# A change to a kernel

A Trainium2 kernel in Tile for eight cores. Each change is traced through the code before it is run; then its result is given, and at the end why.

## The reference

~~~python
import numpy as np
import jax
import jax.numpy as jnp
def _softmax(x, axis=-1):
    return jax.nn.softmax(x, axis=axis)
def _gelu(x):
    return jax.nn.gelu(x, approximate=True)
def _silu(x):
    return jax.nn.silu(x)
def _sigmoid(x):
    return jax.nn.sigmoid(x)
def _layernorm(x, axis=-1, eps=1e-05):
    m = jnp.mean(x, axis=axis, keepdims=True)
    v = jnp.var(x, axis=axis, keepdims=True)
    return (x - m) / jnp.sqrt(v + eps)
def _scatter_add(tgt, idx, src, axis=0):
    return tgt.at[idx].add(src)
def _segment_sum(src, seg, n):
    return jax.ops.segment_sum(src, seg, n)
kernel_name = 'mk_adj_preln_d4_adj_r2_e48ccd'
def setup_float32(seed: int=0):
    np.random.seed(seed)
    _w = jnp.asarray
    def _rec_inputs():
        import jax
        import jax.numpy as jnp
        _gk = jax.random.key(0)
        x = -0.0005207 + 1.001 * jax.random.normal(jax.random.fold_in(_gk, 1), (4096, 128), jnp.float32)
        _a = jax.random.bernoulli(jax.random.fold_in(_gk, 2), 0.000976562, (4096, 4096))
        _a = jnp.logical_or(_a, jnp.swapaxes(_a, -1, -2))
        _a = jnp.logical_or(_a, jnp.eye(4096, dtype=bool))
        _af = _a.astype(jnp.float32)
        _af = _af * jax.random.uniform(jax.random.fold_in(_gk, 3), (4096, 4096), jnp.float32, 0.05, 1)
        adj = _af
        return (x, adj)
    x, adj = _rec_inputs()
    def _L0_gnn_setup():
        import jax, jax.numpy as jnp
        import numpy as np
        N = 8192
        IN_DIM = 128
        OUT_DIM = 128
        def _message(X, A, W):
            deg = jnp.sum(A, axis=1, keepdims=True)
            A_norm = A / jnp.where(deg > 0, deg, 1.0)
            return A_norm @ X @ W
        key = jax.random.key(0)
        k1, k2, k3, k4 = jax.random.split(key, 4)
        X = jax.random.normal(k1, (N, IN_DIM), dtype=jnp.float32)
        A = jax.random.uniform(k2, (N, N), dtype=jnp.float32)
        W_in = jax.random.normal(k3, (IN_DIM, OUT_DIM), dtype=jnp.float32) / np.sqrt(IN_DIM)
        W_out = jax.random.normal(k4, (IN_DIM, OUT_DIM), dtype=jnp.float32) / np.sqrt(IN_DIM)
        return {'X': X, 'A': A, 'W_in': W_in, 'W_out': W_out}
    _L0_gnn_all = _L0_gnn_setup()
    _L0_gnn_in = {k: v for k, v in _L0_gnn_all.items() if k in ('W_in', 'W_out')}
    del _L0_gnn_all
    def _L1_gnn_setup():
        import jax, jax.numpy as jnp
        import numpy as np
        N, E, D = (4096, 4096, 128)
        key = jax.random.key(0)
        k1, k2 = jax.random.split(key)
        X = jax.random.normal(k1, (N, D), dtype=jnp.float32)
        H = jax.random.uniform(k2, (N, E), dtype=jnp.float32)
        return {'X': X, 'H': H}
    _L1_gnn_all = _L1_gnn_setup()
    _L1_gnn_in = {k: v for k, v in _L1_gnn_all.items() if k in ()}
    del _L1_gnn_all
    def _L2_gnn_setup():
        import jax, jax.numpy as jnp
        import numpy as np
        N = 8192
        F_IN = 128
        F_OUT = 128
        key = jax.random.key(0)
        k1, k2, k3 = jax.random.split(key, 3)
        x = jax.random.normal(k1, (N, F_IN), dtype=jnp.float32)
        adj = jax.random.uniform(k2, (N, N), dtype=jnp.float32)
        stdv = 1.0 / np.sqrt(F_OUT)
        w = jax.random.uniform(k3, (2 * F_IN, F_OUT), dtype=jnp.float32, minval=-stdv, maxval=stdv)
        return {'input': x, 'adj': adj, 'weight': w}
    _L2_gnn_all = _L2_gnn_setup()
    _L2_gnn_in = {k: v for k, v in _L2_gnn_all.items() if k in ('weight',)}
    del _L2_gnn_all
    def _L3_gnn_setup():
        import jax, jax.numpy as jnp
        import numpy as np
        N = 8192
        U = 128
        AVG_DEGREE = 32
        key = jax.random.key(0)
        kx, ka, kw = jax.random.split(key, 3)
        x = jax.random.normal(kx, (N, U), dtype=jnp.float32)
        adj = (jax.random.uniform(ka, (N, N)) < AVG_DEGREE / N).astype(jnp.float32)
        W = jax.random.normal(kw, (U, U), dtype=jnp.float32) * 0.05
        b = jnp.zeros((U,), dtype=jnp.float32)
        return {'x': x, 'adj': adj, 'W': W, 'b': b}
    _L3_gnn_all = _L3_gnn_setup()
    _L3_gnn_in = {k: v for k, v in _L3_gnn_all.items() if k in ('W', 'b')}
    del _L3_gnn_all
    return {'x': x, 'adj': adj, 'L0_gnn_W_in': _L0_gnn_in['W_in'], 'L0_gnn_W_out': _L0_gnn_in['W_out'], 'L2_gnn_weight': _L2_gnn_in['weight'], 'L3_gnn_W': _L3_gnn_in['W'], 'L3_gnn_b': _L3_gnn_in['b']}
def reference_float32(x, adj, L0_gnn_W_in, L0_gnn_W_out, L2_gnn_weight, L3_gnn_W, L3_gnn_b):
    import jax
    import jax.numpy as jnp
    def _L0_gnn_ref(X, A, W_in, W_out):
        import jax, jax.numpy as jnp
        import numpy as np
        N = 8192
        IN_DIM = 128
        OUT_DIM = 128
        def _message(X, A, W):
            deg = jnp.sum(A, axis=1, keepdims=True)
            A_norm = A / jnp.where(deg > 0, deg, 1.0)
            return A_norm @ X @ W
        X_in = _message(X, A, W_in)
        X_out = _message(X, A.T, W_out)
        return X_in + X_out
    def _L1_gnn_ref(X, H):
        import jax, jax.numpy as jnp
        import numpy as np
        N, E, D = (4096, 4096, 128)
        msg = jnp.matmul(H.T, X)
        inv_deg = 1.0 / H.sum(axis=0)
        inv_deg = jnp.where(jnp.isinf(inv_deg), 0.0, inv_deg)
        return msg * inv_deg[:, None]
    def _L2_gnn_ref(input, adj, weight):
        import jax, jax.numpy as jnp
        import numpy as np
        N = 8192
        F_IN = 128
        F_OUT = 128
        support = adj @ input
        h = jnp.concatenate([input, support], axis=1)
        return h @ weight
    def _L3_gnn_ref(x, adj, W, b):
        import jax, jax.numpy as jnp
        import numpy as np
        N = 8192
        U = 128
        AVG_DEGREE = 32
        adj = jax.lax.stop_gradient(adj)
        neigh1 = adj @ x
        x1 = jax.nn.swish(neigh1 @ W + b)
        neigh2 = adj @ x1
        x2 = jax.nn.swish(neigh2 @ W + b)
        return x2
    h = jnp.maximum(_layernorm(x, axis=-1), 0.0)
    x = x + _L0_gnn_ref(h, adj, L0_gnn_W_in, L0_gnn_W_out)
    h = jnp.maximum(_layernorm(x, axis=-1), 0.0)
    x = x + _L1_gnn_ref(h, adj)
    h = jnp.maximum(_layernorm(x, axis=-1), 0.0)
    x = x + _L2_gnn_ref(h, adj, L2_gnn_weight)
    h = jnp.maximum(_layernorm(x, axis=-1), 0.0)
    x = x + _L3_gnn_ref(h, adj, L3_gnn_W, L3_gnn_b)
    return x
_drawn_inputs = setup_float32
def setup_float32(seed=0):
    import zlib
    import numpy as np
    out = dict(_drawn_inputs(seed))
    spreads = {'L3_gnn_b': (0.0, 0.1)}
    factors = {}
    for name, (base, spread) in spreads.items():
        noise = np.random.default_rng([zlib.crc32(name.encode()), seed]).standard_normal(out[name].shape)
        drawn = base * np.exp(spread * noise) if base else spread * noise
        out[name] = jnp.asarray(drawn.astype(out[name].dtype))
    for name, factor in factors.items():
        out[name] = (out[name] * factor).astype(out[name].dtype)
    return out
def setup_inputs():
    return {k: jnp.asarray(v).astype(jnp.bfloat16) for k, v in setup_float32(0).items()}
def reference(**inputs):
    out = reference_float32(**{k: v.astype(jnp.float32) for k, v in inputs.items()})
    return jax.tree.map(lambda v: v.astype(jnp.bfloat16), out)
~~~

## The kernel

This version passes the check below.

~~~python
from concourse import mybir
from concourse.masks import make_identity
BF = mybir.dt.bfloat16
F32 = mybir.dt.float32
ALU = mybir.AluOpType
ACT = mybir.ActivationFunctionType
CORES = ("core_a", "core_b", "hbm")
G = [list(range(8))]
EPS = 1e-5
def input_shard_spec():
    return {"x": (CORES, None), "adj": (CORES, None)}
def kernel(tc, ins, outs):
    nc = tc.nc
    x, adj, out = ins["x"], ins["adj"], outs[0]
    from contextlib import ExitStack
    with ExitStack() as ctx:
        sb = ctx.enter_context(tc.sbuf_pool(name="sb", bufs=1))
        wk = ctx.enter_context(tc.sbuf_pool(name="wk", bufs=3))
        ps = ctx.enter_context(tc.psum_pool(name="ps", bufs=1))
        A0 = [sb.tile([128, 512], BF, name=f"A0_{b}") for b in range(4)]
        A = [None] + [sb.tile([128, 4, 512], BF, name=f"A{s}") for s in range(1, 8)]
        AT = [sb.tile([128, 2, 512], BF, name=f"AT{j}") for j in range(14)]
        S7 = sb.tile([128, 16, 128], BF, name="S7")
        AT7 = sb.tile([128, 2, 512, 2], BF, name="BT")
        xs = sb.tile([128, 4, 128], BF, name="xs")
        wio = sb.tile([128, 256], BF, name="wio")
        wa = sb.tile([128, 128], BF, name="wa")
        wb = sb.tile([128, 128], BF, name="wb")
        w3 = sb.tile([128, 128], BF, name="w3")
        b3 = sb.tile([128, 128], BF, name="b3")
        bb = sb.tile([128, 128], BF, name="bb")
        ones = sb.tile([128, 128], BF, name="ones")
        ftp = [sb.tile([128, 2, 128], BF, name=f"ftp{h}") for h in range(2)]
        ident = sb.tile([128, 128], BF, name="ident")
        ctx.enter_context(tc.manual_schedule(engines={mybir.EngineType.PE, mybir.EngineType.DVE, mybir.EngineType.Activation, mybir.EngineType.SP, mybir.EngineType.Pool}))
        nc.scalar.preload_act_table(ACT.Sqrt)
        make_identity(nc, ident[:])
        nc.sync.dma_start(out=xs[:], in_=x.rearrange("(p b) f -> p b f", b=4))
        av = adj.rearrange("(p b) j -> p b j", b=4)
        for b in range(4):
            nc.sync.dma_start(out=A0[b][:], in_=av[:, b, 0:512])
            if b == 1:
                nc.sync.dma_start(out=wio[:, 0:128], in_=ins["L0_gnn_W_in"][:, :])
                nc.sync.dma_start(out=wio[:, 128:256], in_=ins["L0_gnn_W_out"][:, :])
        for s in range(1, 8):
            nc.sync.dma_start(out=A[s][:], in_=av[:, :, s * 512:(s + 1) * 512])
        nc.sync.dma_start(out=S7[:], in_=adj.rearrange("(a g) (s k r) -> s k a g r", g=16, s=8, k=4)[7])
        nc.gpsimd.memset(b3[:], 0.0)
        nc.gpsimd.memset(ones[:], 1.0)
        for h in range(2):
            nc.gpsimd.memset(ftp[h][:], 0.0)
        warm = sb.tile([128, 512], BF, name="warm")
        nc.vector.memset(warm[:], 0.0)
        def bank(tag, bufs, shape=(128, 512), dt=F32):
            return ps.tile(list(shape), dt, name=tag, tag=tag, bufs=bufs)
        def keep_warm(n, cols=512):
            dump = bank("misc", 2)
            for _ in range(n):
                nc.tensor.matmul(dump[:, 0:cols], warm[:, 0:128], warm[:, 0:cols], start=True, stop=True)
        keep_warm(5)
        gall = sb.tile([128, 8, 516], BF, name="gall")
        rs0 = [sb.tile([128, 8, 258], BF, name=f"rs0_{h}") for h in range(2)]
        rs1 = [sb.tile([128, 8, 128], BF, name=f"rs1_{c}") for c in range(4)]
        h2a = [sb.tile([128, 8, 128], BF, name=f"h2a_{c}") for c in range(4)]
        h3a = [sb.tile([128, 8, 128], BF, name=f"h3a_{c}") for c in range(4)]
        x1a = [sb.tile([128, 8, 128], BF, name=f"x1a_{c}") for c in range(4)]
        fin = [sb.tile([128, 8, 256], BF, name=f"fin_{c}") for c in range(5)]
        bufs = [gall, *rs0, *rs1, *h2a, *h3a, *x1a, *fin]
        nsem = len(bufs)
        gi = sb.tile([128, 4, 129], BF, name="gi")
        go = sb.tile([128, 4, 129], BF, name="go")
        snd0 = [sb.tile([128, 8, 2, 129], BF, name=f"snd0_{h}") for h in range(2)]
        snd1 = [sb.tile([128, 8, 128], BF, name=f"snd1_{c}") for c in range(4)]
        h1 = [sb.tile([128, 128], BF, name=f"h1_{b}") for b in range(4)]
        h2 = [sb.tile([128, 128], BF, name=f"h2_{c}") for c in range(4)]
        h2T = [sb.tile([128, 128], BF, name=f"h2T_{c}") for c in range(4)]
        h3 = [sb.tile([128, 128], BF, name=f"h3_{c}") for c in range(4)]
        x1s = [sb.tile([128, 128], BF, name=f"x1s_{c}") for c in range(4)]
        xo = [sb.tile([128, 2, 128], BF, name=f"xo_{c}") for c in range(5)]
        xp = [sb.tile([128, 128], F32, name=f"xp_{b}") for b in range(4)]
        x1 = [sb.tile([128, 128], F32, name=f"x1_{b}") for b in range(4)]
        x2 = [sb.tile([128, 128], F32, name=f"x2_{b}") for b in range(4)]
        x3p = [sb.tile([128, 2, 128], F32, name=f"x3_{h}") for h in range(2)]
        x3 = [x3p[b // 2][:, b % 2, :] for b in range(4)]
        eps = sb.tile([128, 1], F32, name="eps")
        nc.vector.memset(eps[:], EPS)
        def layernorm_relu(dst, src):
            st = wk.tile([128, 6], F32, name="st", bufs=4)
            mv = wk.tile([128, 2], F32, name="mv", bufs=4)
            rstd = wk.tile([128, 1], F32, name="rstd", bufs=4)
            r = wk.tile([128, 128], F32, name="r", bufs=4)
            def variance():
                nc.vector.bn_aggr(mv[:], st[:])
                nc.scalar.activation(rstd[:], mv[:, 1:2], ACT.Sqrt, bias=eps[:])
            return [lambda: nc.vector.bn_stats(st[:], src),
                    variance,
                    lambda: nc.vector.tensor_scalar(r[:], src, mv[:, 0:1], 0.0, ALU.subtract, ALU.max),
                    lambda: nc.vector.reciprocal(rstd[:], rstd[:]),
                    lambda: nc.vector.tensor_scalar(dst, r[:], rstd[:], None, ALU.mult)]
        def weave(first, second=(), lag=0):
            first, second = list(first), list(second)
            for i in range(max(len(first), lag + len(second))):
                if i < len(first):
                    first[i]()
                if 0 <= i - lag < len(second):
                    second[i - lag]()
        h0 = sb.tile([128, 4, 128], BF, name="h0")
        h0T = sb.tile([128, 4, 128], BF, name="h0T")
        nc.vector.memset(gi[:, :, 128:129], 1.0)
        nc.vector.memset(go[:, :, 128:129], 1.0)
        st0 = wk.tile([128, 4, 6], F32, name="st0", bufs=1)
        mv0 = wk.tile([128, 4, 2], F32, name="mv0", bufs=1)
        rs = wk.tile([128, 4], F32, name="rs", bufs=1)
        nm = wk.tile([128, 2], F32, name="nm", bufs=1)
        r0 = wk.tile([128, 2, 128], F32, name="r0", bufs=1)
        for b in range(4):
            nc.vector.bn_stats(st0[:, b, :], xs[:, b, :])
        for b in range(4):
            nc.vector.bn_aggr(mv0[:, b, :], st0[:, b, :])
        nc.scalar.activation(rs[:], mv0[:, :, 1:2].rearrange("p b o -> p (b o)"), ACT.Sqrt, bias=eps[:])
        for b in range(2):
            nc.vector.tensor_scalar(r0[:, b, :], xs[:, b, :], mv0[:, b, 0:1], 0.0, ALU.subtract, ALU.max)
        nc.vector.reciprocal(rs[:], rs[:])
        nc.vector.scalar_tensor_tensor(nm[:], mv0[:, 2:4, 0:1].rearrange("p b o -> p (b o)"), -1.0, rs[:, 2:4], ALU.mult, ALU.mult)
        for b in range(2):
            nc.vector.tensor_scalar(h0[:, b, :], r0[:, b, :], rs[:, b:b + 1], None, ALU.mult)
        for b in range(2, 4):
            nc.scalar.activation(h0[:, b, :], xs[:, b, :], ACT.Relu, bias=nm[:, b - 2:b - 1], scale=rs[:, b:b + 1])
        def tile_of(s, bq, b):
            return A[s][:, b, bq:512:4] if s else A0[b][:, bq:512:4]
        def project(h):
            pt = bank("misc", 2, (128, 256), BF)
            for k in range(2):
                nc.tensor.transpose(pt[:, k * 128:(k + 1) * 128], h0[:, 2 * h + k, :], ident[:])
            nc.vector.tensor_copy(h0T[:, 2 * h:2 * h + 2, :], pt[:].rearrange("p (b f) -> p b f", b=2))
        def project2(h):
            pg = bank("med", 2)
            for k in range(2):
                nc.tensor.matmul(pg[:, k * 256:(k + 1) * 256], h0T[:, 2 * h + k, :], wio[:], start=True, stop=True)
            v = pg[:].rearrange("p (k w f) -> p k w f", k=2, w=2)
            nc.vector.tensor_copy(go[:, 2 * h:2 * h + 2, 0:128], v[:, :, 1, :])
            nc.scalar.copy(gi[:, 2 * h:2 * h + 2, 0:128], v[:, :, 0, :])
        with tc.collective(replica_groups=G, shared_outs=[t[:] for t in bufs], sems=nsem) as cc:
            sem = dict(zip([id(t) for t in bufs], cc.sems))
            def bcast(dst, src, part=slice(0, 128), **how):
                inc = cc.remote_dma_broadcast_einops(dst[part, :, :], src, remote_sem=sem[id(dst)], **how)
                cc.wait_inc(sem[id(dst)], inc, acquire=[dst[:]])
            AG = dict(repeat="R p f -> S p R f")
            A2A = dict(rearrange="R p S f -> S p R f")
            def partials(s, hb):
                pc = bank("med", 2, (128, 2, 129))
                for bb in range(2):
                    for b in range(4):
                        nc.tensor.matmul(pc[:, bb, :], tile_of(s, 2 * hb + bb, b), go[:, b, :], start=b == 0, stop=b == 3)
                if s == 7 and hb == 1:
                    nc.scalar.copy(snd0[hb][:, s, :, :], pc[:])
                else:
                    nc.vector.tensor_copy(snd0[hb][:, s, :, :], pc[:])
            def transposes(s, hb, eng):
                tp = bank("big", 4, (128, 2, 512), BF)
                for bb in range(2):
                    for b in range(4):
                        nc.tensor.transpose(tp[:, bb, b * 128:(b + 1) * 128], tile_of(s, 2 * hb + bb, b), ident[:])
                if eng == "v":
                    nc.vector.tensor_copy(AT[2 * s + hb][:], tp[:])
                else:
                    nc.scalar.copy(AT[2 * s + hb][:], tp[:])
            tp0 = [bank("big", 4, (128, 2, 512), BF) for _ in range(2)]
            for b in range(4):
                for bq in range(4):
                    nc.tensor.transpose(tp0[bq // 2][:, bq % 2, b * 128:(b + 1) * 128], tile_of(0, bq, b), ident[:])
            project(0)
            project(1)
            project2(0)
            project2(1)
            for hb in range(2):
                nc.scalar.copy(AT[hb][:], tp0[hb][:])
            transposes(1, 0, "s")
            transposes(1, 1, "s")
            bcast(gall, gi[:].rearrange("p b f -> p (b f)"), **AG)
            for s in range(8):
                if s > 5:
                    transposes(2, s - 6, "s")
                for hb in range(2):
                    partials(s, hb)
            for hb in range(2):
                bcast(rs0[hb], snd0[hb][:].rearrange("p s b f -> p s (b f)"), **A2A)
            def at(j):
                return AT[j // 2][:, j % 2, :] if j < 28 else AT7[:, j // 2 - 14, :, j % 2]
            def transposes7(h):
                i = S7[:].rearrange("p g r -> p (g r)").bitcast(F32).rearrange("p (g c h) -> p h g c", g=16, h=2)[:, h]
                o = AT7[:, h].rearrange("p n w -> p (n w)").bitcast(F32).rearrange("p (b a k) -> p k b a", b=4, k=4)
                nc.vector.transpose(o, i)
            rsum = sb.tile([128, 4, 129], F32, name="rsum")
            d0 = sb.tile([128, 4], F32, name="d0")
            inv0 = sb.tile([128, 4], F32, name="inv0")
            inv1 = sb.tile([128, 4], F32, name="inv1")
            z = sb.tile([128, 4], F32, name="z")
            def l0_sum(h):
                t4 = wk.tile([128, 4, 258], BF, name="t4", bufs=2)
                t2 = wk.tile([128, 2, 258], BF, name="t2", bufs=2)
                return [lambda: nc.vector.tensor_add(t4[:], rs0[h][:, 0:4, :], rs0[h][:, 4:8, :]),
                        lambda: nc.vector.tensor_add(t2[:], t4[:, 0:2, :], t4[:, 2:4, :]),
                        lambda: nc.vector.tensor_add(rsum[:, 2 * h:2 * h + 2, :].rearrange("p b f -> p (b f)"), t2[:, 0, :], t2[:, 1, :])]
            def l1_degrees():
                degc = rsum[:, :, 128:129].rearrange("p b o -> p (b o)")
                nc.gpsimd.tensor_scalar(z[:], degc, 0.0, None, ALU.is_equal)
                nc.gpsimd.tensor_add(inv1[:], degc, z[:])
                nc.vector.reciprocal(inv1[:], inv1[:])
                nc.gpsimd.tensor_scalar(z[:], z[:], -1.0, 1.0, ALU.mult, ALU.add)
                nc.gpsimd.tensor_mul(inv1[:], inv1[:], z[:])
            for i in range(8):
                transposes(3 + i // 2, i % 2, "s" if i % 2 else "v")
                if i in (2, 4):
                    transposes7(i // 2 - 1)
            nc.scalar.dma_start(out=wa[:], in_=ins["L2_gnn_weight"][0:128, :])
            nc.scalar.dma_start(out=wb[:], in_=ins["L2_gnn_weight"][128:256, :])
            nc.scalar.dma_start(out=w3[:], in_=ins["L3_gnn_W"][:, :])
            nc.scalar.dma_start(out=b3[0:1, :], in_=ins["L3_gnn_b"][None, :])
            nc.scalar.dma_start(out=bb[:], in_=ins["L3_gnn_b"][None, :].to_broadcast([128, 128]))
            def l0_degrees(h):
                degc = rsum[:, 2 * h:2 * h + 2, 128:129].rearrange("p b o -> p (b o)")
                return [lambda: nc.vector.scalar_tensor_tensor(d0[:, 2 * h:2 * h + 2], degc, 0.0, degc, ALU.is_le, ALU.max),
                        lambda: nc.vector.reciprocal(inv0[:, 2 * h:2 * h + 2], d0[:, 2 * h:2 * h + 2])]
            def l0_x(b):
                nc.gpsimd.tensor_scalar(xp[b][:], rsum[:, b, 0:128], inv0[:, b:b + 1], None, ALU.mult)
                nc.gpsimd.tensor_add(xp[b][:], xp[b][:], xs[:, b, :])
            acc = []
            rd = [wk.tile([128, 1], F32, name="rd", bufs=4) for _ in range(4)]
            rd1 = [wk.tile([128, 1], F32, name="rd1", bufs=4) for _ in range(4)]
            for b in range(4):
                acc.append(bank("big", 4, (128, 129)) if b < 2 else bank("med", 2, (128, 129)))
                for j in range(32):
                    nc.tensor.matmul(acc[b][:], at(j)[:, b * 128:(b + 1) * 128], gall[:, j // 4, (j % 4) * 129:(j % 4 + 1) * 129],
                                     start=j == 0, stop=j == 31)
            def row_degree(b):
                deg = acc[b][:, 128:129]
                return [lambda: nc.vector.tensor_scalar(rd1[b][:], deg, 0.0, None, ALU.is_le),
                        lambda: nc.vector.scalar_tensor_tensor(rd[b][:], deg, 1.0, rd1[b][:], ALU.mult, ALU.max),
                        lambda: nc.vector.reciprocal(rd[b][:], rd[b][:])]
            def l0_chain(b):
                return [lambda: nc.vector.scalar_tensor_tensor(x1[b][:], acc[b][:, 0:128], rd[b][:], xp[b][:], ALU.mult, ALU.add),
                        *layernorm_relu(h1[b][:], x1[b][:])]
            x0 = [lambda: nc.vector.scalar_tensor_tensor(xp[0][:], rsum[:, 0, 0:128], inv0[:, 0:1], xs[:, 0, :], ALU.mult, ALU.add)]
            steps = {**{f"p{h}": l0_sum(h) for h in range(2)}, **{f"g{h}": l0_degrees(h) for h in range(2)}, "x0": x0,
                     **{f"r{b}": row_degree(b) for b in range(4)}, **{f"c{b}": l0_chain(b) for b in range(4)},
                     "x1": [lambda: l0_x(1)], "x2": [lambda: l0_x(2), lambda: l0_x(3)]}
            for k in ("p0 p0 p0 p1 g0 r0 g0 x1 r0 p1 r0 x0 p1 c0 g1 r1 c0 g1 x2 x2 r1 c0 r1 c0 c1 c0 c1 c0 c1 r2 c1 r2 c1 r2 c1 "
                      "c2 c2 c2 r3 c2 r3 c2 r3 c2 c3 c3 c3 c3 c3 c3").split():
                steps[k].pop(0)()
            l1_degrees()
            def l1_mm(pbs, c, b):
                for s in range(8):
                    nc.tensor.matmul(pbs[s // 4][:, s % 4 * 128:(s % 4 + 1) * 128], tile_of(s, c, b), h1[b][:],
                                     start=b == 0 and s % 4 == 0, stop=b == 3, skip_group_check=True)
            def l1_send(pbs, c):
                for hs in range(2):
                    dst = snd1[c][:, hs * 4:hs * 4 + 4, :]
                    src = pbs[hs][:].rearrange("p (s f) -> p s f", s=4)
                    if hs == 0 and c != 2:
                        nc.vector.tensor_copy(dst, src)
                    else:
                        nc.scalar.copy(dst, src)
                bcast(rs1[c], snd1[c][:], **A2A)
            def l1_sum(c):
                sm = bank("misc", 2, (128, 128))
                for r in range(8):
                    nc.tensor.matmul(sm[:], ident[:], rs1[c][:, r, :], start=r == 0, stop=r == 7)
                return [lambda: nc.vector.scalar_tensor_tensor(x2[c][:], sm[:], inv1[:, c:c + 1], x1[c][:], ALU.mult, ALU.add),
                        *layernorm_relu(h2[c][:], x2[c][:]),
                        lambda: bcast(h2a[c], h2[c][:], **AG)]
            def l1_sum_vector(c):
                u4 = wk.tile([128, 4, 128], BF, name="u4", bufs=1)
                u2 = wk.tile([128, 2, 128], BF, name="u2", bufs=1)
                u1 = wk.tile([128, 128], F32, name="u1", bufs=1)
                return [lambda: nc.vector.tensor_add(u4[:], rs1[c][:, 0:4, :], rs1[c][:, 4:8, :]),
                        lambda: nc.vector.tensor_add(u2[:], u4[:, 0:2, :], u4[:, 2:4, :]),
                        lambda: nc.vector.tensor_add(u1[:], u2[:, 0, :], u2[:, 1, :]),
                        lambda: nc.vector.scalar_tensor_tensor(x2[c][:], u1[:], inv1[:, c:c + 1], x1[c][:], ALU.mult, ALU.add),
                        *layernorm_relu(h2[c][:], x2[c][:]),
                        lambda: bcast(h2a[c], h2[c][:], **AG)]
            def l2_own(c):
                tr = bank("med", 2, (128, 128), BF)
                nc.tensor.transpose(tr[:], h2[c][:], ident[:])
                nc.scalar.copy(h2T[c][:], tr[:])
            ROWS = [(128, slice(0, 128), slice(b, b + 1)) for b in range(4)]
            class Pass:
                def __init__(self, src, pieces, evac):
                    self.pieces = pieces
                    self.F = [bank("big", 4, (128, bs.stop - bs.start, w)) for w, _, bs in pieces]
                    self.done = [0] * len(pieces)
                    self.src = src
                    self.evac = evac
                    self.ft = [None] * len(pieces)
                def run(self, i, *cs, part=range(8)):
                    w, rows, bs = self.pieces[i]
                    for c in cs:
                        for r in part:
                            j = 4 * r + c
                            rhs = at(j).rearrange("q (b p) -> q b p", b=4)[:, bs, rows]
                            nc.tensor.matmul(self.F[i][:], self.src[c][:, r, :], rhs,
                                             start=self.done[i] == 0, stop=self.done[i] == 31)
                            self.done[i] += 1
                    if self.done[i] == 32 and w < 128:
                        self.ft[i] = ftp[bs.start // 2]
                        nc.vector.tensor_copy(self.ft[i][:, :, rows], self.F[i][:])
                    elif self.done[i] == 32:
                        self.ft[i] = wk.tile([128, bs.stop - bs.start, w], BF, name=f"ft{w}_{bs.stop - bs.start}", bufs=4)
                        if self.evac == "s":
                            nc.scalar.copy(self.ft[i][:], self.F[i][:])
                        elif self.evac == "g":
                            nc.gpsimd.tensor_copy(self.ft[i][:], self.F[i][:])
                        else:
                            nc.vector.tensor_copy(self.ft[i][:], self.F[i][:])
            pbs = {c: [bank("big", 4) for _ in range(2)] for c in range(2)}
            for b in range(3):
                for c in range(2):
                    l1_mm(pbs[c], c, b)
            for c in range(2):
                l1_mm(pbs[c], c, 3)
                l1_send(pbs[c], c)
            pb2 = [bank("big", 4) for _ in range(2)]
            for b in range(4):
                l1_mm(pb2, 2, b)
            l1_send(pb2, 2)
            weave(l1_sum_vector(0))
            pb3 = [bank("big", 4) for _ in range(2)]
            for b in range(2):
                l1_mm(pb3, 3, b)
            sum1 = l1_sum(1)
            for b in range(2, 4):
                l1_mm(pb3, 3, b)
            l1_send(pb3, 3)
            sum2 = l1_sum(2)
            weave(sum1, sum2, 3)
            l2 = Pass(h2a, ROWS, "s")
            l2_pn = {}
            def l2_mm(b):
                l2_pn[b] = bank("med", 2, (128, 128))
                nc.tensor.matmul(l2_pn[b][:], h2T[b][:], wa[:], start=True, stop=False)
                nc.tensor.matmul(l2_pn[b][:], l2.ft[b][:, 0, :], wb[:], start=False, stop=True)
            def l2_post(b):
                return [lambda: nc.vector.tensor_add(x3[b], l2_pn[b][:], x2[b][:]),
                        *layernorm_relu(h3[b][:], x3[b]),
                        lambda: bcast(h3a[b], h3[b][:], **AG)]
            EARLY, LATE = range(6), range(6, 8)
            l2.run(0, 0)
            l2.run(1, 0)
            weave(l1_sum(3))
            l2.run(2, 0)
            l2_own(0)
            l2.run(3, 0)
            l2.run(0, 1)
            l2_own(1)
            l2.run(1, 1)
            l2.run(2, 1)
            l2_own(2)
            l2.run(3, 1)
            l2.run(0, 2)
            l2_own(3)
            l2.run(0, 3)
            l2.run(1, 2, part=EARLY)
            l2_mm(0)
            l2.run(1, 2, part=LATE)
            l2.run(1, 3)
            l2.run(2, 2, part=EARLY)
            l2_mm(1)
            weave(l2_post(0), l2_post(1), 4)
            l2.run(2, 2, part=LATE)
            l2.run(2, 3)
            l2.run(3, 2, part=EARLY)
            l2_mm(2)
            l2.run(3, 2, part=LATE)
            l2.run(3, 3)
            l3 = Pass(h3a, ROWS, "v")
            l3.run(0, 0, part=EARLY)
            l2_mm(3)
            l3.run(0, 0, part=LATE)
            weave(l2_post(2), l2_post(3), 4)
            nc.scalar.preload_act_table(ACT.Silu)
            def l3_mm(pn, ft, bias):
                if bias:
                    nc.tensor.matmul(pn, ones[:], b3[:], start=True, stop=False)
                nc.tensor.matmul(pn, ft, w3[:], start=not bias, stop=True)
            def l3a_out(b):
                pn = bank("med", 2, (128, 128))
                l3_mm(pn[:], l3.ft[b][:, 0, :], b == 3)
                pre = pn
                if b < 3:
                    pre = wk.tile([128, 128], F32, name="pre")
                    nc.vector.tensor_add(pre[:], pn[:], bb[:])
                nc.scalar.activation(x1s[b][:], pre[:], ACT.Silu)
                bcast(x1a[b], x1s[b][:], **AG)
            l3.run(1, 0)
            l3.run(0, 1)
            l3.run(1, 1)
            l3.run(2, 0, 1)
            l3.run(0, 2)
            l3.run(1, 2)
            l3.run(0, 3)
            l3.run(1, 3)
            l3a_out(0)
            l3.run(2, 2)
            l3a_out(1)
            l3.run(2, 3)
            l3.run(3, 0)
            l3a_out(2)
            l3.run(3, 1, 2, 3)
            cuts = [(0, 0, 64), (0, 64, 128), (2, 0, 64), (2, 64, 96), (2, 96, 128)]
            l4 = Pass(x1a, [(hi - lo, slice(lo, hi), slice(b, b + 2)) for b, lo, hi in cuts], "v")
            l4.run(0, 0)
            l3a_out(3)
            def l3b_out(i):
                w, rows, bs = l4.pieces[i]
                pn = bank("med", 2, (128, 2, 128))
                sl = wk.tile([128, 2, 128], F32, name="sl")
                for k in range(2):
                    l3_mm(pn[:, k, :], l4.ft[i][:, k, :], True)
                nc.scalar.activation(sl[rows, :, :], pn[rows, :, :], ACT.Silu)
                nc.vector.tensor_add(xo[i][rows, :, :], sl[rows, :, :], x3p[bs.start // 2][rows, :, :])
                bcast(fin[i], xo[i][rows, :, :].rearrange("p k f -> p (k f)"), part=rows, **AG)
            def store(i, queue=nc.sync):
                w, rows, bs = l4.pieces[i]
                queue.dma_start(out=out.rearrange("(r p b) f -> p r b f", r=8, b=4)[rows, :, bs, :],
                                  in_=fin[i][rows, :, :].rearrange("p r (b f) -> p r b f", b=2))
            l4.run(1, 0)
            for c in range(1, 3):
                for i in range(2):
                    l4.run(i, c)
            l4.run(0, 3)
            l4.run(1, 3)
            l4.run(2, 0)
            l3b_out(0)
            store(0)
            l4.run(2, 1)
            l3b_out(1)
            store(1)
            l4.run(2, 2, 3)
            l4.run(3, 0)
            l4.run(3, 1)
            l3b_out(2)
            l4.run(3, 2, 3)
            l4.run(4, 0)
            l4.run(4, 1)
            l3b_out(3)
            store(3)
            l4.run(4, 2, 3)
            l3b_out(4)
            store(2, nc.scalar)
            store(4)
~~~

## The check

Each version is built for the chip and then run in the instruction-level simulator with its race detector on. The run must end, and the outputs must be finite and agree with the reference within bounds. A version can fail by a data race, a semaphore race, a deadlock, NaN or inf, wrong values, a read of memory that it has not written, or a refusal by the build. The simulator fills memory that was never written with NaN and refuses most reads of bytes that still belong to an earlier tile. Tile gives a tile its slot at its first write; tiles of one tag take their slots in the order in which the code first writes them, while other ready work may be reordered; a deadlock over slots is found when the kernel is built. The race detector takes semaphore waits and drains, with what follows from them, as order. Queue order serves between TensorE's matmuls and transposes, except in the row-tile case below; on another engine it does not order a compute instruction's write after an earlier compute instruction's read, whatever the distance. It also counts as data races, when nothing orders them, two engines on one PSUM bank and 32-partition quadrant, reads included; two matmuls from different row tiles of one tiling mode into one bank and quadrant; and two Pool instructions in which different Q7 cores both read or both write the same 16 partitions, the cores being counted from each operand's start partition. A wait on an engine's compute instruction covers its earlier compute instructions. Most reads of SBUF or PSUM bytes last written under another tensor's name are refused, padding included.

## Change 1, to the kernel above

~~~diff
--- before.py
+++ after.py
@@ -27,7 +27,7 @@
         wa = sb.tile([128, 128], BF, name="wa")
         wb = sb.tile([128, 128], BF, name="wb")
         w3 = sb.tile([128, 128], BF, name="w3")
-        b3 = sb.tile([128, 128], BF, name="b3")
+        b3 = sb.tile([128, 2, 128], BF, name="b3")
         bb = sb.tile([128, 128], BF, name="bb")
         ones = sb.tile([128, 128], BF, name="ones")
         ftp = [sb.tile([128, 2, 128], BF, name=f"ftp{h}") for h in range(2)]
@@ -216,7 +216,7 @@
             nc.scalar.dma_start(out=wa[:], in_=ins["L2_gnn_weight"][0:128, :])
             nc.scalar.dma_start(out=wb[:], in_=ins["L2_gnn_weight"][128:256, :])
             nc.scalar.dma_start(out=w3[:], in_=ins["L3_gnn_W"][:, :])
-            nc.scalar.dma_start(out=b3[0:1, :], in_=ins["L3_gnn_b"][None, :])
+            nc.scalar.dma_start(out=b3[0:1, :, :], in_=ins["L3_gnn_b"][None, None, :].to_broadcast([1, 2, 128]))
             nc.scalar.dma_start(out=bb[:], in_=ins["L3_gnn_b"][None, :].to_broadcast([128, 128]))
             def l0_degrees(h):
                 degc = rsum[:, 2 * h:2 * h + 2, 128:129].rearrange("p b o -> p (b o)")
@@ -303,7 +303,10 @@
                             self.done[i] += 1
                     if self.done[i] == 32 and w < 128:
                         self.ft[i] = ftp[bs.start // 2]
-                        nc.vector.tensor_copy(self.ft[i][:, :, rows], self.F[i][:])
+                        if i == len(self.pieces) - 1:
+                            nc.scalar.copy(self.ft[i][:, :, rows], self.F[i][:])
+                        else:
+                            nc.vector.tensor_copy(self.ft[i][:, :, rows], self.F[i][:])
                     elif self.done[i] == 32:
                         self.ft[i] = wk.tile([128, bs.stop - bs.start, w], BF, name=f"ft{w}_{bs.stop - bs.start}", bufs=4)
                         if self.evac == "s":
@@ -365,9 +368,11 @@
             l2.run(1, 3)
             l2.run(2, 2, part=EARLY)
             l2_mm(1)
-            weave(l2_post(0), l2_post(1), 4)
+            post0, post1 = l2_post(0), l2_post(1)
+            weave(post0, post1[:2], 4)
             l2.run(2, 2, part=LATE)
             l2.run(2, 3)
+            weave(post1[2:])
             l2.run(3, 2, part=EARLY)
             l2_mm(2)
             l2.run(3, 2, part=LATE)
@@ -380,7 +385,7 @@
             nc.scalar.preload_act_table(ACT.Silu)
             def l3_mm(pn, ft, bias):
                 if bias:
-                    nc.tensor.matmul(pn, ones[:], b3[:], start=True, stop=False)
+                    nc.tensor.matmul(pn, ones[:], b3[:, 0, :], start=True, stop=False)
                 nc.tensor.matmul(pn, ft, w3[:], start=not bias, stop=True)
             def l3a_out(b):
                 pn = bank("med", 2, (128, 128))
@@ -410,12 +415,16 @@
             l4 = Pass(x1a, [(hi - lo, slice(lo, hi), slice(b, b + 2)) for b, lo, hi in cuts], "v")
             l4.run(0, 0)
             l3a_out(3)
+            def l3b_bias():
+                pn = bank("med", 2, (128, 2, 128))
+                nc.tensor.matmul(pn[:], ones[:], b3[:], start=True, stop=False, skip_group_check=True)
+                return pn
             def l3b_out(i):
                 w, rows, bs = l4.pieces[i]
-                pn = bank("med", 2, (128, 2, 128))
+                pn = l4_pn[bs.start // 2]
                 sl = wk.tile([128, 2, 128], F32, name="sl")
                 for k in range(2):
-                    l3_mm(pn[:, k, :], l4.ft[i][:, k, :], True)
+                    nc.tensor.matmul(pn[:, k, :], l4.ft[i][:, k, :], w3[:], start=False, stop=True, skip_group_check=True)
                 nc.scalar.activation(sl[rows, :, :], pn[rows, :, :], ACT.Silu)
                 nc.vector.tensor_add(xo[i][rows, :, :], sl[rows, :, :], x3p[bs.start // 2][rows, :, :])
                 bcast(fin[i], xo[i][rows, :, :].rearrange("p k f -> p (k f)"), part=rows, **AG)
@@ -424,6 +433,7 @@
                 queue.dma_start(out=out.rearrange("(r p b) f -> p r b f", r=8, b=4)[rows, :, bs, :],
                                   in_=fin[i][rows, :, :].rearrange("p r (b f) -> p r b f", b=2))
             l4.run(1, 0)
+            l4_pn = [l3b_bias() for _ in range(2)]
             for c in range(1, 3):
                 for i in range(2):
                     l4.run(i, c)
~~~

### Trace

1. Hunks in order.
 - (a) `b3` becomes [128, 2, 128] bf16, adding 256 bytes per partition.
 - (b) The bias DMA fills `b3[0:1, :, :]` from a broadcast source.
 - (c) In `Pass.run`, the last narrow piece is evacuated by ScalarE instead of VectorE (tiles `F[4]`, `ftp[1]`).
 - (d) `l2_post(1)` is split: two steps woven with `post0`, the other five after `l2.run(2, 3)`.
 - (e) `l3_mm` reads `b3[:, 0, :]`.
 - (f) New `l3b_bias`: a "med" bank of [128, 2, 128] F32, with one 256-column bias matmul.
 - (g) `l3b_out` takes `l4_pn[bs.start // 2]` and accumulates with `start=False`.
 - (h) `l4_pn` is made after `l4.run(1, 0)`, two banks.

2. Is `b3` fully written before it is read? `nc.gpsimd.memset(b3[:], 0.0)` covers all 512 bytes of each partition, then the DMA writes partition 0, both copies. The source repeats through a step of 0, and the destination names each element once. The DMA is issued from ScalarE with no cast. `ones.T @ b3` sums one bias row and 127 zero rows, so every output row receives the bias. `l3_mm` with `b3[:, 0, :]` in `l3a_out(3)` gives the same sum. These reads have writers under their own name.

3. Is the bias matmul legal? The moving operand `b3[:]` is 2 x 128 = 256 columns, and the output is 256 fp32 = 1024 bytes, inside one 2 KiB bank. `start=True` clears the bits of the bank on all four quadrants; the write then sets them for the 256 columns. Later `start=False` matmuls add there.

4. "med" slots: there are two. `l3a_out(2)` and `l3a_out(3)` were the last users. `l3a_out(3)` is issued before `l4_pn`, and its bank is read by the Silu activation. `l3a_out(2)`'s bank is read by the `tensor_add`. Both readers precede the new first writes in code order, and nothing after `l4_pn` calls `bank("med", ...)`. No slot cycle arises.

5. Hunk (c): ScalarE reads PSUM `F[4]` of [128, 2, 32] and writes `ftp[1][:, :, 96:128]` in SBUF. ScalarE may do both. `i == len(self.pieces) - 1` is true only for i = 4 within the narrow branch, as ROWS pieces have w = 128. The earlier PE readers of `ftp[1]` in `l3b_out(3)` are a write-after-read on tile `ftp[1]`, for which Tile derives the wait.

6. Hunk (d): `post1` has 7 steps: add, five layernorm steps, bcast. `post1[:2]` is the add and `bn_stats`, run at i = 4 and 5 beside `post0`. `post1[2:]` begins with `variance`, which uses the `st` just written. Tiles `mv`, `rstd` and `r` of post1 are first written after post0's and before those of posts 2 and 3, so creation order holds. `l2_pn[1]` is consumed by the add, before `l2_mm(2)` and `l2_mm(3)` need slots. `h3a[1]` is still broadcast before `l3.run(1, 0)` and `l3.run(0, 1)`; the first L3 run reads `h3a[0]`. The Sqrt comes before `preload_act_table(ACT.Silu)`. Nothing is left unordered.

7. Hunk (g): does accumulating into a shared bank keep each piece's rows right? Pieces 0 and 1 are rows 0:64 and 64:128 of half 0; both use `ftp[0]` and `l4_pn[0]`. The stationary operand is the entire `l4.ft[i][:, k, :]`, 128 columns, so each `l3b_out` writes all 128 output partitions. A row receives its value once only if its columns of `ftp` are still zero at every other piece's matmul.

8. Half 1 first.
 - `l4.run(2, 2, 3)` fills columns 0:64 of `ftp[1]`. `l3b_out(2)` then gives rows 0:64 bias + v, and rows 64:128 bias + 0 from the initial memset.
 - `l4.run(3, 2, 3)` fills 64:96. `l3b_out(3)` gives rows 64:96 bias + v; rows 0:64 become bias + 2v, but these are no longer read.
 - `l4.run(4, 2, 3)` fills 96:128, and `l3b_out(4)` gives rows 96:128 bias + v.
 All three reads are of correct rows.

9. Half 0 by hand. `done[0]` is 8 after `run(0, 0)`, 16 and 24 in the loop over c = 1, 2, and 32 at `l4.run(0, 3)`: columns 0:64 of `ftp[0]` are written. The very next line, `l4.run(1, 3)`, brings `done[1]` to 32 and writes columns 64:128. Only then come `l4.run(2, 0)` and `l3b_out(0)`.

10. So at `l3b_out(0)`, `ftp[0]` is already full, and `l4_pn[0]` becomes bias + v on all 128 rows. Rows 0:64 are read, correctly. `l3b_out(1)` then repeats the same two matmuls with `start=False`, the has_written bits being set; per the Trainium skill's page on PSUM, such a matmul adds where the bit is set. Rows 64:128 become bias + 2v.

11. Could some order save it? The writes of `ftp[0]` precede the matmuls in code order, and Tile treats that as a read-after-write: `l3b_out(0)` waits for both copies. The doubling holds on every schedule. In the version before the change, `l3_mm(..., True)` restarted the bank with the bias at each piece, so full `ftp` columns did no harm.

12. Is it visible? `sl[64:128]` becomes silu(bias + 2v) in place of silu(bias + v), v being `(adj @ x1) @ W`. The result is added to `x3p[0]` and broadcast through `fin[1]`, which `store(1)` writes out: rows 64:128 of two of four blocks on each core, a quarter of the output. Everything stays finite. The bias spread is 0.1, so v dominates and its doubling is not a rounding effect.

13. Weighing: the operands, slots, bank size and dependencies of the other hunks close. The sole fault found is the double accumulation for piece 1, certain on every schedule and silent on chip and in the race detector. The forecast is that the run ends with finite outputs that disagree with the reference.

Verdict before the run: it gives wrong values (chance of passing: 4 in 100).

### Result

The version gave wrong values.

~~~text
AssertionError: relative error 3.026008e-01 > 2e-2
assert 0.3026008205799389 < 0.02
~~~

## Trying a fix

Steps 9 to 12 found this: `l3b_out(1)` adds a second product to `l4_pn[0]`, so 3.026e-01 against 2e-2 is piece 1's doubled `v`. One repair is to add each half-0 product once; `l3b_out(0)` already covers all 128 rows, so piece 1 needs no matmul.

~~~diff
--- before.py
+++ after.py
@@ -424,5 +424,5 @@
                 pn = l4_pn[bs.start // 2]
                 sl = wk.tile([128, 2, 128], F32, name="sl")
-                for k in range(2):
+                for k in range(2 if i != 1 else 0):
                     nc.tensor.matmul(pn[:, k, :], l4.ft[i][:, k, :], w3[:], start=False, stop=True, skip_group_check=True)
                 nc.scalar.activation(sl[rows, :, :], pn[rows, :, :], ACT.Silu)
~~~

Both copies into `ftp[0]` precede the matmuls of `l3b_out(0)`, so after them all 128 rows of `l4_pn[0]` hold bias + v, and piece 1 only reads rows 64:128. Half 1 stays right, its later columns being zero until each piece is evacuated. The patch adds no tile, bank or write. The remaining risk is a second numerical error hidden beneath the first, which step 8 and the plausible size of the error speak against. Chance of passing: 93 in 100.

The patched version passed the check.

The pass confirms that adding `w3`'s product once to `l4_pn[0]` cures the fault; the patched version was not run on a chip. All hunks of the change stay, and two matmuls fall away. The price is a hard-coded `i != 1`: piece 1 is right only while `l4.run(1, 3)` stands before `l3b_out(0)`. Half 1 needs no mending. No hunk was tested alone.

## Why change 1 failed

The Trainium skill's PSUM page gives the deciding rule: a matmul without `first_mm` adds where the has_written bit is set. That addition is real on trn2, so a chip would be wrong too, silently.

Before the change the same shared `ftp[0]` did no harm, because `l3_mm(pn[:, k, :], ..., True)` wrote the bias anew with `start=True` for every piece.

The trace in hindsight. The forecast before the first run was right, and steps 9 to 11 decided it.

Rows 0:64 of half 1 become bias + 2v at `l3b_out(3)`, and after `l3b_out(4)` bias + 3v, both after their read. That is still so in the patched version, which passed.

The result settles that the doubling is visible.

To carry over. When per-piece matmuls change from restarting a bank to accumulating with `start=False`, check that each stationary operand is zero in the columns of every other piece still to be read at the moment its matmul runs, not only at the start; where it is not, the product of those columns must not be added again before their rows are read.
